# A change to a kernel

A Trainium2 kernel in Tile for eight cores. Each change is traced through the code before it is run; then its result is given, and at the end why.

## The inputs

From the reference program:

~~~python
kernel_name = 'mk_metaformer_d1_conv_nhwc384_47ad5f'
~~~

The reference program's inputs, by name, type and shape, before any split over the cores:

~~~text
x: bfloat16 [4, 32, 32, 384]
L0_conv_w_q: bfloat16 [384, 384]
L0_conv_b_q: bfloat16 [384]
L0_conv_w_off0: bfloat16 [3, 3, 64, 384]
L0_conv_b_off0: bfloat16 [384]
L0_conv_ln_g: bfloat16 [384]
L0_conv_ln_b: bfloat16 [384]
L0_conv_w_offp: bfloat16 [64, 2]
L0_conv_w_k: bfloat16 [384, 384]
L0_conv_b_k: bfloat16 [384]
L0_conv_w_v: bfloat16 [384, 384]
L0_conv_b_v: bfloat16 [384]
L0_conv_w_out: bfloat16 [384, 384]
L0_conv_b_out: bfloat16 [384]
L0_conv_rpe: bfloat16 [63, 63, 6]
L0_ffn_gate_w: bfloat16 [384, 4]
L0_ffn_gate_b: bfloat16 [4]
L0_ffn_w1: bfloat16 [4, 384, 1536]
L0_ffn_b1: bfloat16 [4, 1536]
L0_ffn_w2: bfloat16 [4, 1536, 384]
L0_ffn_b2: bfloat16 [4, 384]
~~~

## The kernel

This version passes the check below. Parts that the changes do not touch are left out, as marked.

~~~python
import numpy as np
import concourse.bass as bass
from concourse import mybir
from concourse.libnrt import PhysicalAddress, get_dma_mask_from_physical, logical_to_physical_core_id
BF = mybir.dt.bfloat16
F32 = mybir.dt.float32
HF = mybir.dt.float16
I32 = mybir.dt.int32
AF = mybir.ActivationFunctionType
OP = mybir.AluOpType
AX = mybir.AxisListType
# ... lines 12 to 18 stand in the diff
        "L0_conv_w_k": (None, "hbm"),
        "L0_conv_w_v": (None, "hbm"),
        "L0_conv_b_k": ("hbm",),
        "L0_conv_b_v": ("hbm",),
        "L0_conv_rpe": (None, None, "hbm"),
# ... lines 24 to 39 stand in the diff
    for v in range(98):
        u = v - 46
        if u > 0:
            for i in range(25):
                a[i, v] = max(0.0, 1.0 - abs(u / 2.0 - (i + 1)))
    return a
def pair_exchange(tc, nc, transfers):
    with tc.collective(replica_groups=[list(range(8))], shared_outs=[d for d, _ in transfers], sems=2) as cc:
        arrived, passed = cc.sems
        ps = cc.remote_sem_update_broadcast(passed).ins
        for arm in tc.SwitchCoreId([mybir.EngineType.Pool], n=512):
            lg = arm.logical % 128
            me = logical_to_physical_core_id(lg, arm.node_id_4, trn_type="TRN2")
            sib = logical_to_physical_core_id(lg ^ 1, arm.node_id_4, trn_type="TRN2")
            mask = get_dma_mask_from_physical(me, sib)
            pa = PhysicalAddress.from_phys(sib)
            n = 0
            for d, s in transfers:
                cc.remote_dma(d, s, remote_sem=arrived, pid=pa.pnc, routing_id=arm.pa.rid, dma_engine_mask=mask)
                n += bin(mask).count("1")
        cc.wait_inc(arrived, n, acquire=[d for d, _ in transfers])
        cc.wait_inc(passed, ps.remote_sem_inc(), acquire=[d for d, _ in transfers])
def kernel(tc, ins, outs):
    nc = tc.nc
    V, S, G, T = nc.vector, nc.scalar, nc.gpsimd, nc.tensor
    W = {k.replace("L0_conv_", "c_").replace("L0_ffn_", "f_"): v for k, v in ins.items()}
    x = W["x"]
    out = outs[0]
    pid = nc.partition_id()
    hh = pid % 2
    own = hh * 192
    oth = 192 - hh * 192
    cst_d = nc.inline_tensor(_consts(), name="cst_tab")
    ups_d = nc.inline_tensor(_upsample(), name="ups_tab")
    idn_d = nc.inline_tensor(np.eye(128, dtype=np.float32), name="idn_tab")
    D = nc.dram_tensor("samp_tab", [6 * GROWS // 2, 256], HF)
    TB = nc.dram_tensor("bias_tab", [3 * HSTRIDE // 1088, 1088], HF)
    import contextlib
    es = contextlib.ExitStack()
    with es:
        cp = es.enter_context(tc.tile_pool(name="const", bufs=1))
        ps = es.enter_context(tc.tile_pool(name="psum", bufs=1, space=PSUM))
        def pS(name="pS"):
            return ps.tile([128, 1024], F32, name=name, tag="S", bufs=2)
        def pO(name="pO"):
            return ps.tile([128, 1024], F32, name=name, tag="O", bufs=1)
        def pM(name="pM"):
            return ps.tile([128, 512], F32, name=name, tag="M", bufs=2)
        fa = es.enter_context(contextlib.ExitStack())
# ... lines 89 to 240 stand in the diff
        d_sb = ap_.tile([128, 3, 512], F32, name="d_sb")
# ... lines 242 to 320 stand in the diff
                                     in_offset=bass.IndirectOffsetOnAxis(ap=ix[:, t * 6 + j:t * 6 + j + 1], axis=1))
            a0 = wp.tile([128, 6, 64], F32, name="a0", tag="a0")
            a1 = wp.tile([128, 6, 64], F32, name="a1", tag="a1")
            xs = wp.tile([128, 6, 64], HF, name="xs")
            wv = [cw[:, i, t * 6:t * 6 + 6].unsqueeze(2).broadcast_to([128, 6, 64]) for i in range(4)]
            V.tensor_tensor(a0[:], gt_[:, :, 0, :], wv[0], op=OP.mult)
            for i in range(1, 4):
                V.tensor_tensor(a1[:], gt_[:, :, i, :], wv[i], op=OP.mult)
                V.tensor_tensor((xs if i == 3 else a0)[:], a0[:], a1[:], op=OP.add)
# ... lines 330 to 408 stand in the diff
        G.memset(at_snd[64:128, 1, :], 0.0)
        for h in range(3):
            rc = wp.tile([64, 1024], F32, name="rc", tag="gath", bufs=2)
            S.activation(rc[:], acc[h][64:128, :], AF.Ln)
            S.activation(rc[:], rc[:], AF.Exp, scale=-1.0)
            p0, k = (64 * h, 0) if h < 2 else (0, 1)
            V.tensor_tensor(at_own[p0:p0 + 64, k, :], acc[h][0:64, bass.ds(hh * 512, 512)], rc[:, bass.ds(hh * 512, 512)], op=OP.mult)
            V.tensor_tensor(at_snd[p0:p0 + 64, k, :], acc[h][0:64, bass.ds(512 - hh * 512, 512)], rc[:, bass.ds(512 - hh * 512, 512)], op=OP.mult)
        pair_exchange(tc, nc, [(at_rcv[:].rearrange("p k n -> p (k n)"), at_snd[:].rearrange("p k n -> p (k n)"))])
# ... lines 418 to 428 stand in the diff
            V.tensor_tensor(xb[:, t, :], xo[:, t, :], bob[:], op=OP.add)
        for t in range(4):
            y_ps = pM("y_ps")
            sl = slice(t * 128, (t + 1) * 128)
            parts = ((at_own[:, 0, sl], wo[0]), (at_own[0:64, 1, sl], wo[1]), (at_rcv[:, 0, sl], wo[2]), (at_rcv[0:64, 1, sl], wo[3]))
            for i, (l, r) in enumerate(parts):
# ... lines 435 to 441 stand in the diff
            tp = pM("tpf")
            for t in range(4):
                T.transpose(tp[:, t * 128:(t + 1) * 128], tn[:, t, k * 128:(k + 1) * 128], idf[:])
            S.copy(tnb[:, k, :], tp[:])
            V.tensor_copy(tnT[:, k, :], tp[:])
        g_ps = pM("g_ps")
        for t in range(4):
            for k in range(3):
                T.matmul(g_ps[:, t * 4:(t + 1) * 4], tnT[:, k, t * 128:(t + 1) * 128], gw[:, k, :], start=(k == 0), stop=(k == 2))
        sc = cp.tile([128, 4, 4], F32, name="gsc")
        V.tensor_tensor(sc[:], g_ps[:, 0:16].rearrange("p (t e) -> p t e", t=4), gbb[:].unsqueeze(1).broadcast_to([128, 4, 4]), op=OP.add)
        mx = cp.tile([128, 4], F32, name="gmx")
        V.tensor_reduce(mx[:], sc[:], axis=AX.X, op=OP.max)
        mxb = mx[:].unsqueeze(2).broadcast_to([128, 4, 4])
        ex = cp.tile([128, 4, 4], F32, name="gex")
        V.tensor_tensor(ex[:], sc[:], mxb, op=OP.subtract)
        S.activation(ex[:], ex[:], AF.Exp)
        sm = cp.tile([128, 4], F32, name="gsm")
        V.tensor_reduce(sm[:], ex[:], axis=AX.X, op=OP.add)
        V.reciprocal(sm[:], sm[:])
        pr = cp.tile([128, 4, 4], F32, name="gpr")
        V.tensor_tensor(pr[:], ex[:], sm[:].unsqueeze(2).broadcast_to([128, 4, 4]), op=OP.mult)
# ... lines 464 to 466 left out
        for e in range(4):
            for f in range(4):
                if f != e:
                    V.tensor_tensor(cm[:], pr[:, :, f], pr[:, :, e], op=OP.is_ge if f < e else OP.is_gt)
                    V.tensor_tensor(rk[:, :, e], rk[:, :, e], cm[:], op=OP.add)
        mk = cp.tile([128, 4, 4], F32, name="gmk")
        V.tensor_scalar(mk[:], rk[:], 1.5, None, op0=OP.is_lt)
        V.tensor_tensor(mk[:], mk[:], pr[:], op=OP.mult)
        V.tensor_reduce(sm[:], mk[:], axis=AX.X, op=OP.add)
        V.tensor_scalar(sm[:], sm[:], 1e-9, None, op0=OP.add)
        V.reciprocal(sm[:], sm[:])
        V.tensor_tensor(mk[:], mk[:], sm[:].unsqueeze(2).broadcast_to([128, 4, 4]), op=OP.mult)
        mT_ps = pM("mT_ps")
        for t in range(4):
            T.transpose(mT_ps[0:4, t * 128:(t + 1) * 128], mk[:, t, :], idf[:])
        mT = cp.tile([4, 512], BF, name="mT")
        V.tensor_copy(mT[:], mT_ps[0:4, :])
        for t in range(4):
# ... lines 485 to 492 stand in the diff
                h_ps = pS("h_ps")
                for k in range(3):
                    T.matmul(h_ps[:, 0:512], w1[e][:, k, m * 128:(m + 1) * 128], tnb[:, k, :], start=(k == 0), stop=(k == 2))
                S.activation(hT[:, m, :], h_ps[:, 0:512], AF.Gelu, bias=b1[:, e, m:m + 1])
            for t in range(4):
# ... lines 498 to 506 stand in the diff
~~~

## The check

Each version is built for the chip and then run in the instruction-level simulator with its race detector on. The run must end, and the outputs must be finite and agree with the reference within bounds. A version can fail by a data race, a semaphore race, a deadlock, NaN or inf, wrong values, a read of memory that it has not written, or a refusal by the build. The simulator fills memory that was never written with NaN and refuses most reads of bytes that still belong to an earlier tile. Tile gives a tile its slot at its first write; tiles of one tag take their slots in the order in which the code first writes them, while other ready work may be reordered; a deadlock over slots is found when the kernel is built. The race detector takes semaphore waits and drains, with what follows from them, as order. Queue order serves between TensorE's matmuls and transposes, except in the row-tile case below; on another engine it does not order a compute instruction's write after an earlier compute instruction's read, whatever the distance. It also counts as data races, when nothing orders them, two engines on one PSUM bank and 32-partition quadrant, reads included; two matmuls from different row tiles of one tiling mode into one bank and quadrant; and two Pool instructions in which different Q7 cores both read or both write the same 16 partitions, the cores being counted from each operand's start partition. A wait on an engine's compute instruction covers its earlier compute instructions. Most reads of SBUF or PSUM bytes last written under another tensor's name are refused, padding included.

## Change 1, to the kernel above

~~~diff
--- before.py
+++ after.py
@@ -12,7 +12,7 @@
 PSUM = bass.MemoryType.PSUM
 NKX, NU, WW = 64, 96, 34
 HSTRIDE = NKX * NU * WW
-GROWS = 33 * 34
+GROWS = 33 * 32
 def input_shard_spec():
     return {
         "x": (("core_a", "core_b"), None, None, None),
@@ -24,16 +24,15 @@
     }
 def _consts():
     p = np.arange(128)
-    c = np.zeros((2, 128, 112), np.float32)
+    c = np.zeros((2, 128, 96), np.float32)
+    gb = np.broadcast_to((np.arange(6) * GROWS + 32) * 128.0, (128, 4, 6))
+    hb = np.broadcast_to(np.arange(3) * float(HSTRIDE), (128, 4, 3))
     for hh in range(2):
         ref = np.zeros((128, 4, 6, 2), np.float32)
-        gb = np.zeros((128, 4, 6), np.float32)
         for t in range(4):
             ref[:, t, :, 0] = (p % 32)[:, None]
             ref[:, t, :, 1] = (16 * hh + 4 * t + p // 32)[:, None]
-            gb[:, t, :] = ((np.arange(6) + 3 * hh) % 6 * GROWS * 128)[None, :]
-        hb = np.broadcast_to((np.arange(3) * HSTRIDE)[None, None, :], (128, 4, 3))
-        c[hh] = np.concatenate([ref.reshape(128, 48), gb.reshape(128, 24), hb.reshape(128, 12), np.zeros((128, 28))], 1)
+        c[hh] = np.concatenate([ref.reshape(128, 48), gb.reshape(128, 24), hb.reshape(128, 12), np.zeros((128, 12))], 1)
     return c
 def _upsample():
     a = np.zeros((25, 98), np.float32)
@@ -89,152 +88,139 @@
         ap_ = fa.enter_context(tc.tile_pool(name="front", bufs=1))
         wp = fa.enter_context(tc.tile_pool(name="work", bufs=2))
         xt = ap_.tile([128, 8, 384], BF, name="xt")
+        xg = x[0].rearrange("y x c -> (y x) c").rearrange("(t p) c -> p t c", p=128)
         for i in range(4):
-            nc.sync.dma_start(out=xt[:, 2 * i:2 * i + 2, :], in_=x[0].rearrange("y x c -> (y x) c").rearrange("(t p) c -> p t c", p=128)[:, 2 * i:2 * i + 2, :])
+            nc.sync.dma_start(out=xt[:, 2 * i:2 * i + 2, :], in_=xg[:, 2 * i:2 * i + 2, :])
         idf = cp.tile([128, 128], F32, name="idf")
         G.dma_start(out=idf[:], in_=idn_d[:])
-        cst = ap_.tile([128, 112], F32, name="cst")
+        wq = ap_.tile([128, 3, 384], BF, name="wq")
+        nc.sync.dma_start(out=wq[:], in_=W["c_w_q"].rearrange("(k p) c -> p k c", p=128))
+        vecs = {}
+        with nc.allow_non_contiguous_dma(reason="small vectors"):
+            for nm in ("c_b_q", "c_b_off0", "c_ln_g", "c_ln_b"):
+                vb = cp.tile([128, 3], BF, name=nm + "_b")
+                G.dma_start(out=vb[:], in_=W[nm].rearrange("(k p) -> p k", p=128))
+                vf = cp.tile([128, 3], F32, name=nm + "_f")
+                G.tensor_copy(vf[:], vb[:])
+                vecs[nm] = vf
+        wc = ap_.tile([128, 3, 9, 128], BF, name="wc")
+        V.memset(wc[:], 0.0)
+        for j in range(6):
+            nc.sync.dma_start(out=wc[(j % 2) * 64:(j % 2) * 64 + 64, j // 2, :, (j % 2) * 64:(j % 2) * 64 + 64],
+                              in_=W["c_w_off0"][:, :, :, j * 64:j * 64 + 64].rearrange("a b i o -> i (a b) o"))
+        cst = ap_.tile([128, 96], F32, name="cst")
         G.dma_start(out=cst[:], in_=cst_d[bass.ds(hh, 1), :, :].rearrange("o p c -> (o p) c"))
         ups32 = ap_.tile([25, 98], F32, name="ups32")
         G.dma_start(out=ups32[:], in_=ups_d[:])
+        rp = ap_.tile([25, 25, 3], BF, name="rp")
+        G.dma_start(out=rp[:], in_=W["c_rpe"][0:25, 0:25, :])
+        woff = ap_.tile([128, 2], BF, name="woff")
+        for j in range(2):
+            G.dma_start(out=woff[j * 64:j * 64 + 64, :], in_=W["c_w_offp"][:, :])
+        wqo = ap_.tile([128, 3, 192], BF, name="wqo")
+        G.dma_start(out=wqo[:], in_=W["c_w_q"][:, bass.ds(own, 192)].rearrange("(k p) c -> p k c", p=128))
+        bb = ap_.tile([128, 2, 2], BF, name="bb")
+        V.memset(bb[:], 0.0)
+        for i, (src, o) in enumerate(((W["c_b_q"], own), (W["c_b_k"], 0))):
+            G.dma_start(out=bb[:, i, 0:1], in_=src[bass.ds(o, 128)].rearrange("(p o) -> p o", o=1))
+            G.dma_start(out=bb[0:64, i, 1:2], in_=src[bass.ds(o + 128, 64)].rearrange("(p o) -> p o", o=1))
+        wkv = ap_.tile([128, 3, 2, 192], BF, name="wkv")
+        for i, nm in enumerate(("c_w_k", "c_w_v")):
+            nc.sync.dma_start(out=wkv[:, :, i, :], in_=W[nm].rearrange("(k p) c -> p k c", p=128))
         idb = cp.tile([128, 128], HF, name="idb")
         V.tensor_copy(idb[:], idf[:])
         ups = ap_.tile([25, 98], BF, name="ups")
         V.tensor_copy(ups[:], ups32[:])
-        def rot_cols(dst3, src, eng):
-            eng.dma_start(out=dst3[:, :, 0:192], in_=src[:, bass.ds(own, 192)].rearrange("(k p) c -> p k c", p=128))
-            eng.dma_start(out=dst3[:, :, 192:384], in_=src[:, bass.ds(oth, 192)].rearrange("(k p) c -> p k c", p=128))
-        wq = ap_.tile([128, 3, 384], BF, name="wq")
-        rot_cols(wq, W["c_w_q"], nc.sync)
-        vecs = {}
-        for nm in ("c_b_q", "c_b_off0", "c_ln_g", "c_ln_b"):
-            vb = cp.tile([128, 3], BF, name=nm + "_b")
-            src = W[nm]
-            nc.sync.dma_start(out=vb[:, 0:1], in_=src[bass.ds(own, 128)].rearrange("(p o) -> p o", o=1))
-            nc.sync.dma_start(out=vb[0:64, 1:2], in_=src[bass.ds(own + 128, 64)].rearrange("(p o) -> p o", o=1))
-            nc.sync.dma_start(out=vb[64:128, 1:2], in_=src[bass.ds(oth, 64)].rearrange("(p o) -> p o", o=1))
-            nc.sync.dma_start(out=vb[:, 2:3], in_=src[bass.ds(oth + 64, 128)].rearrange("(p o) -> p o", o=1))
-            vf = cp.tile([128, 3], F32, name=nm + "_f")
-            V.tensor_copy(vf[:], vb[:])
-            vecs[nm] = vf
-        wc = ap_.tile([128, 3, 9, 128], BF, name="wc")
-        G.memset(wc[:], 0.0)
-        for j in range(6):
-            goff = own + j * 64 if j < 3 else oth + (j - 3) * 64
-            nc.sync.dma_start(
-                out=wc[(j % 2) * 64:(j % 2) * 64 + 64, j // 2, :, (j % 2) * 64:(j % 2) * 64 + 64],
-                in_=W["c_w_off0"][:, :, :, bass.ds(goff, 64)].rearrange("a b i o -> i (a b) o"))
+        ones = cp.tile([128, 128], BF, name="ones")
+        V.memset(ones[:], 1.0)
+        epsv = cp.tile([128, 3], F32, name="epsv")
+        for i, e in enumerate((1e-6, 1e-3, 1e-5)):
+            V.memset(epsv[:, i:i + 1], e)
         wo12 = ap_.tile([128, 3, 12], BF, name="wo12")
         G.memset(wo12[:], 0.0)
         for j in range(6):
-            nc.sync.dma_start(out=wo12[(j % 2) * 64:(j % 2) * 64 + 64, j // 2, 2 * j:2 * j + 2], in_=W["c_w_offp"][:, :])
-        rp = ap_.tile([25, 25, 3], BF, name="rp")
-        nc.sync.dma_start(out=rp[:], in_=W["c_rpe"][0:25, 0:25, :])
-        ones = cp.tile([128, 128], BF, name="ones")
-        V.memset(ones[:], 1.0)
-        nhalf = cp.tile([128, 8], F32, name="nhalf")
-        G.memset(nhalf[:], -0.5)
-        eps3 = cp.tile([128, 1], F32, name="eps3")
-        G.memset(eps3[:], 1e-3)
-        wkv = []
-        for half in range(2):
-            wt = ap_.tile([128, 3, 2, 192], BF, name=f"wkv{half}")
-            a, b = (own, oth) if half == 0 else (oth, own)
-            for i, nm in enumerate(("c_w_k", "c_w_v")):
-                src = W[nm]
-                nc.sync.dma_start(out=wt[:, 0, i, :], in_=src[bass.ds(a, 128), :])
-                nc.sync.dma_start(out=wt[0:64, 1, i, :], in_=src[bass.ds(a + 128, 64), :])
-                nc.sync.dma_start(out=wt[64:128, 1, i, :], in_=src[bass.ds(b, 64), :])
-                nc.sync.dma_start(out=wt[:, 2, i, :], in_=src[bass.ds(b + 64, 128), :])
-            wkv.append(wt)
-        bkb = ap_.tile([128, 2], BF, name="bkb")
-        V.memset(bkb[:], 0.0)
-        nc.sync.dma_start(out=bkb[:, 0:1], in_=W["c_b_k"][0:128].rearrange("(p o) -> p o", o=1))
-        nc.sync.dma_start(out=bkb[0:64, 1:2], in_=W["c_b_k"][128:192].rearrange("(p o) -> p o", o=1))
-        bk8 = cp.tile([128, 2], F32, name="bk8")
-        V.tensor_scalar(bk8[:], bkb[:], 0.125, None, op0=OP.mult)
-        def bcast(nm, n, dt=BF):
-            t = cp.tile([128, n], BF, name=nm + "_bc")
-            G.dma_start(out=t[:], in_=W[nm].rearrange("(o c) -> o c", o=1).broadcast_to([128, n]))
-            return t
-        bvb = bcast("c_b_v", 192)
-        bob = bcast("c_b_out", 384)
-        gbb = bcast("f_gate_b", 4)
-        wo = []
-        for nm, r0, n in (("wo0", own, 128), ("wo1", own + 128, 64), ("wo2", oth, 128), ("wo3", oth + 128, 64)):
-            t = cp.tile([n, 384], BF, name=nm)
-            nc.sync.dma_start(out=t[:], in_=W["c_w_out"][bass.ds(r0, n), :])
-            wo.append(t)
-        xo = cp.tile([128, 4, 384], BF, name="xo")
-        nc.sync.dma_start(out=xo[:], in_=x[0].rearrange("y x c -> (y x) c")[bass.ds(hh * 512, 512), :].rearrange("(t p) c -> p t c", p=128))
-        gwb = cp.tile([128, 3, 4], BF, name="gwb")
-        nc.sync.dma_start(out=gwb[:], in_=W["f_gate_w"].rearrange("(k p) e -> p k e", p=128))
-        gw = cp.tile([128, 3, 4], F32, name="gw")
-        V.tensor_copy(gw[:], gwb[:])
-        b1b = cp.tile([128, 4, 12], BF, name="b1b")
-        with nc.allow_non_contiguous_dma(reason="small"):
-            G.dma_start(out=b1b[:], in_=W["f_b1"].rearrange("e (k p) -> p e k", p=128))
-        b1 = cp.tile([128, 4, 12], F32, name="b1")
-        V.tensor_copy(b1[:], b1b[:])
-        b2 = cp.tile([4, 384], BF, name="b2")
-        nc.sync.dma_start(out=b2[:], in_=W["f_b2"][:, :])
-        w1 = [None] * 4
-        w2 = [None] * 4
+            G.tensor_copy(wo12[(j % 2) * 64:(j % 2) * 64 + 64, j // 2, 2 * j:2 * j + 2], woff[(j % 2) * 64:(j % 2) * 64 + 64, :])
+        bq8 = ap_.tile([128, 2, 2], F32, name="bq8")
+        G.tensor_copy(bq8[:, 0, :], bb[:, 0, :])
+        G.tensor_scalar(bq8[:, 1, :], bb[:, 1, :], 0.125, None, op0=OP.mult)
+        S.preload_act_table_set("natural_log_exp_and_others")
+        gj_ps = pM("gj_ps")
+        for h in range(3):
+            T.matmul(gj_ps[0:25, h * 96:(h + 1) * 96], rp[:, :, h], ups[:, 0:96], start=True, stop=True)
+        gj = ap_.tile([25, 288], HF, name="gj")
+        V.tensor_copy(gj[:], gj_ps[0:25, 0:288])
+        f2_ps = pM("f2_ps")
+        for h in range(3):
+            T.matmul(f2_ps[0:96, h * 98:(h + 1) * 98], gj[:, h * 96:(h + 1) * 96], ups[:, 0:98], start=True, stop=True)
+        F2 = ap_.tile([96, 3, 98], HF, name="F2")
+        V.tensor_copy(F2[:], f2_ps[0:96, 0:294].rearrange("p (h v) -> p h v", h=3))
+        TBv = TB[:].rearrange("a b -> (a b)").rearrange("(h k u w) -> h u k w", h=3, k=64, u=96)
+        def hankel(h):
+            a = F2[:, h, :]
+            return bass.AP(a.tensor, a.offset, [list(a.ap[0]), [1, 64], [1, 34]])
         xn = ap_.tile([128, 8, 384], HF, name="xn")
         xnT = ap_.tile([128, 3, 1024], HF, name="xnT")
-        def layer_norm(dst, src, ntile, eps, tag):
-            mv = cp.tile([128, ntile, 2], F32, name=tag + "mv")
-            for t in range(ntile):
+        def ln_stats(src, tiles, ei, tag):
+            n = len(tiles)
+            mv = cp.tile([128, n, 2], F32, name=tag + "mv")
+            for i, t in enumerate(tiles):
                 st = wp.tile([128, 6], F32, name=tag + "st")
                 V.bn_stats(st[:], src[:, t, :])
-                V.bn_aggr(mv[:, t, :], st[:])
-            ve = cp.tile([128, ntile], F32, name=tag + "ve")
-            V.tensor_scalar(ve[:], mv[:, :, 1], eps, None, op0=OP.add)
-            rs = cp.tile([128, ntile], F32, name=tag + "rs")
-            G.tensor_tensor(rs[:], ve[:], nhalf[:, 0:ntile], op=OP.pow)
-            for t in range(ntile):
-                V.tensor_scalar(dst[:, t, :], src[:, t, :], mv[:, t, 0:1], rs[:, t:t + 1], op0=OP.subtract, op1=OP.mult)
-        layer_norm(xn, xt, 8, 1e-6, "lnc")
-        Dv = D[:].rearrange("a b -> (a b)").rearrange("(g y x d c) -> g y x d c", g=6, y=33, x=34, d=2)
-        zz = ap_.tile([128, 512], HF, name="zz")
-        V.memset(zz[:], 0.0)
-        zb = zz[:, 0:64]
-        for g in range(6):
-            nc.sync.dma_start(out=Dv[g, 0, :, 0, :], in_=zz[0:34, 0:64])
-            nc.sync.dma_start(out=Dv[g, 32, :, 1, :], in_=zz[0:34, 0:64])
-            nc.sync.dma_start(out=Dv[g, :, 0, :, :], in_=zz[0:33, 0:128].rearrange("p (d c) -> p d c", d=2))
-            nc.sync.dma_start(out=Dv[g, :, 33, :, :], in_=zz[0:33, 0:128].rearrange("p (d c) -> p d c", d=2))
-        for t in range(8):
-            for r in range(4):
-                Y = 4 * t + r
-                src = xn[32 * r:32 * r + 32, t, :].rearrange("p (g c) -> p g c", g=6)
-                nc.sync.dma_start(out=Dv[:, Y + 1, 1:33, 0, :].rearrange("g x c -> x g c"), in_=src)
-                nc.sync.dma_start(out=Dv[:, Y, 1:33, 1, :].rearrange("g x c -> x g c"), in_=src)
-        for k in range(3):
-            tp = ps.tile([128, 1024], HF, name="tp", tag="M", bufs=2)
-            for t in range(8):
-                T.transpose(tp[:, t * 128:(t + 1) * 128], xn[:, t, k * 128:(k + 1) * 128], idb[:])
-            S.copy(xnT[:, k, :], tp[:])
+                V.bn_aggr(mv[:, i, :], st[:])
+            rs = cp.tile([128, n], F32, name=tag + "rs")
+            S.activation(rs[:], mv[:, :, 1], AF.Ln, bias=epsv[:, ei:ei + 1])
+            S.activation(rs[:], rs[:], AF.Exp, scale=-0.5)
+            nm = cp.tile([128, n], F32, name=tag + "nm")
+            V.scalar_tensor_tensor(out=nm[:], in0=mv[:, :, 0], scalar=-1.0, in1=rs[:], op0=OP.mult, op1=OP.mult)
+            return mv, rs, nm
+        Dv = D[:].rearrange("a b -> (a b)").rearrange("(g r d c) -> g r d c", g=6, d=2, c=64)
+        for half in range(2):
+            tiles = range(4 * half, 4 * half + 4)
+            mv, rs, nm = ln_stats(xt, tiles, 0, f"lnc{half}")
+            for i, t in enumerate(tiles):
+                if t % 2:
+                    S.activation(xn[:, t, :], xt[:, t, :], AF.Identity, scale=rs[:, i:i + 1], bias=nm[:, i:i + 1])
+                else:
+                    V.tensor_scalar(xn[:, t, :], xt[:, t, :], mv[:, i, 0:1], rs[:, i:i + 1], op0=OP.subtract, op1=OP.mult)
+                if t % 2:
+                    for i2 in (t - 1, t):
+                        for dy in range(2):
+                            r0 = i2 * 128 + 32 * (1 - dy)
+                            nc.sync.dma_start(out=Dv[:, r0:r0 + 128, dy, :].rearrange("g p c -> p g c"), in_=xn[:, i2, :].rearrange("p (g c) -> p g c", g=6))
+            for k in range(3):
+                tp = ps.tile([128, 1024], HF, name="tp", tag="M", bufs=2)
+                for i, t in enumerate(tiles):
+                    T.transpose(tp[:, i * 128:(i + 1) * 128], xn[:, t, k * 128:(k + 1) * 128], idb[:])
+                if k % 2:
+                    V.tensor_copy(xnT[:, k, half * 512:(half + 1) * 512], tp[:, 0:512])
+                else:
+                    S.copy(xnT[:, k, half * 512:(half + 1) * 512], tp[:, 0:512])
+        for h in range(3):
+            nc.sync.dma_start(out=TBv[h], in_=hankel(h))
         qp = ap_.tile([128, 3, 34, 34], HF, name="qp")
-        G.memset(qp[:], 0.0)
+        V.memset(qp[:], 0.0)
+        qh = ap_.tile([128, 3, 18, 34], HF, name="qh")
         for c in range(3):
             q_ps = pS("q_ps")
             for half in range(2):
                 for k in range(3):
                     T.matmul(q_ps[:, half * 512:(half + 1) * 512], wq[:, k, c * 128:(c + 1) * 128], xnT[:, k, half * 512:(half + 1) * 512], start=(k == 0), stop=(k == 2))
-            S.activation(qp[:, c, 1:33, 1:33], q_ps[:].rearrange("p (y x) -> p y x", y=32), AF.Identity, bias=vecs["c_b_q"][:, c:c + 1])
-        qh = ap_.tile([128, 3, 18, 34], HF, name="qh")
-        for c in range(3):
+                dst = qp[:, c, 1 + 16 * half:17 + 16 * half, 1:33]
+                src = q_ps[:, half * 512:(half + 1) * 512].rearrange("p (y x) -> p y x", y=16)
+                if half:
+                    V.tensor_scalar(dst, src, vecs["c_b_q"][:, c:c + 1], None, op0=OP.add)
+                else:
+                    S.activation(dst, src, AF.Identity, bias=vecs["c_b_q"][:, c:c + 1])
             V.tensor_copy(qh[:, c, :, :], qp[:, c, bass.ds(hh * 16, 18), :])
         o_sb = ap_.tile([128, 3, 512], F32, name="o_sb")
-        o_h = cp.tile([128, 3, 512], HF, name="o_h", tag="w2_3")
+        o_h = ap_.tile([128, 3, 512], HF, name="o_h")
         for c in range(3):
             o_ps = pM("o_ps")
             for tap in range(9):
                 ky, kx = tap // 3, tap % 3
                 T.matmul(o_ps[:].rearrange("p (y x) -> p y x", y=16), wc[:, c, tap, :], qh[:, c, ky:ky + 16, kx:kx + 32], start=(tap == 0), stop=(tap == 8))
             S.activation(o_sb[:, c, :], o_ps[:], AF.Identity, bias=vecs["c_b_off0"][:, c:c + 1])
-            V.tensor_copy(o_h[:, c, :], o_sb[:, c, :])
+            V.tensor_scalar(o_h[:, c, :], o_ps[:], vecs["c_b_off0"][:, c:c + 1], None, op0=OP.add)
         mu_ps = pM("mu_ps")
         for c in range(3):
             T.matmul(mu_ps[:], ones[:], o_h[:, c, :], start=(c == 0), stop=(c == 2))
@@ -242,79 +228,142 @@
         d2 = ap_.tile([128, 3, 512], HF, name="d2")
         for c in range(3):
             V.scalar_tensor_tensor(out=d_sb[:, c, :], in0=mu_ps[:], scalar=-1.0 / 384, in1=o_sb[:, c, :], op0=OP.mult, op1=OP.add)
-            S.activation(d2[:, c, :], d_sb[:, c, :], AF.Square)
+            S.activation(d2[:, c, :], d_sb[:, c, :], AF.Square, scale=0.0625)
         var_ps = pM("var_ps")
         for c in range(3):
             T.matmul(var_ps[:], ones[:], d2[:, c, :], start=(c == 0), stop=(c == 2))
         rstd = ap_.tile([128, 512], F32, name="rstd")
-        S.activation(rstd[:], var_ps[:], AF.Ln, scale=1.0 / 384, bias=eps3[:])
+        S.activation(rstd[:], var_ps[:], AF.Ln, scale=256.0 / 384, bias=epsv[:, 1:2])
         S.activation(rstd[:], rstd[:], AF.Exp, scale=-0.5)
         ge = ap_.tile([128, 3, 512], HF, name="ge")
-        gl = cp.tile([128, 3, 512], HF, name="gl", tag="w1_0")
+        gl = ap_.tile([128, 3, 512], HF, name="gl")
         for c in range(3):
             z = wp.tile([128, 512], F32, name="z", tag="a0")
             V.tensor_tensor(z[:], d_sb[:, c, :], rstd[:], op=OP.mult)
             gf = wp.tile([128, 512], F32, name="gf", tag="a1")
             S.activation(gf[:], z[:], AF.Gelu, scale=vecs["c_ln_g"][:, c:c + 1], bias=vecs["c_ln_b"][:, c:c + 1])
-            V.tensor_copy(ge[:, c, :], gf[:])
+            G.tensor_copy(ge[:, c, :], gf[:])
             V.tensor_tensor(gl[:, c, :], gf[:], ge[:, c, :], op=OP.subtract)
         off_ps = pM("off_ps")
         for t in range(4):
             for i in range(6):
                 T.matmul(off_ps[:, t * 12:(t + 1) * 12], (ge if i < 3 else gl)[:, i % 3, t * 128:(t + 1) * 128], wo12[:, i % 3, :], start=(i == 0), stop=(i == 5))
         pos = ap_.tile([128, 48], F32, name="pos")
-        th = cp.tile([128, 48], F32, name="th")
-        S.activation(th[:], off_ps[:, 0:48], AF.Tanh)
+        th = ap_.tile([128, 48], F32, name="th")
+        tanh = S.activation(th[:], off_ps[:, 0:48], AF.Tanh)
+        with tc.issue_after(tanh.ins):
+            S.preload_act_table_set("natural_log_exp_and_others")
         V.scalar_tensor_tensor(out=pos[:], in0=th[:], scalar=16.0, in1=cst[:, 0:48], op0=OP.mult, op1=OP.add)
-        def floor_frac(fl, fr, src, n, hi):
+        def floor_clip(fl, src, n, lo, hi):
             ii = wp.tile([128, n], I32, name="ff_i")
             V.tensor_copy(ii[:], src)
             V.tensor_copy(fl, ii[:])
             gt = wp.tile([128, n], F32, name="ff_g")
             V.tensor_tensor(gt[:], fl, src, op=OP.is_gt)
             V.tensor_tensor(fl, fl, gt[:], op=OP.subtract)
-            V.tensor_scalar(fl, fl, hi, None, op0=OP.min)
-            V.tensor_tensor(fr, src, fl, op=OP.subtract)
-        qc = cp.tile([128, 48], F32, name="qc")
-        V.tensor_scalar(qc[:], pos[:], 0.5, 0.0, op0=OP.add, op1=OP.max)
-        V.tensor_scalar(qc[:], qc[:], 33.0, None, op0=OP.min)
-        fl = cp.tile([128, 48], F32, name="fl")
-        fr = cp.tile([128, 48], F32, name="fr")
-        floor_frac(fl[:], fr[:], qc[:], 48, 32.0)
+            V.tensor_scalar(fl, fl, lo, hi, op0=OP.max, op1=OP.min)
+        qc = ap_.tile([128, 48], F32, name="qc")
+        V.tensor_scalar(qc[:], pos[:], -0.5, -1.0, op0=OP.add, op1=OP.max)
+        V.tensor_scalar(qc[:], qc[:], 32.0, None, op0=OP.min)
+        fl = ap_.tile([128, 48], F32, name="fl")
+        floor_clip(fl[:], qc[:], 48, 0.0, 30.0)
         fl3 = fl[:].rearrange("p (a t) -> p a t", t=2)
-        fr3 = fr[:].rearrange("p (a t) -> p a t", t=2)
-        ixf = cp.tile([128, 24], F32, name="ixf")
-        V.scalar_tensor_tensor(out=ixf[:], in0=fl3[:, :, 1], scalar=34.0 * 128, in1=cst[:, 48:72], op0=OP.mult, op1=OP.add)
+        ixf = ap_.tile([128, 24], F32, name="ixf")
+        V.scalar_tensor_tensor(out=ixf[:], in0=fl3[:, :, 1], scalar=32.0 * 128, in1=cst[:, 48:72], op0=OP.mult, op1=OP.add)
         V.scalar_tensor_tensor(out=ixf[:], in0=fl3[:, :, 0], scalar=128.0, in1=ixf[:], op0=OP.mult, op1=OP.add)
-        ix = cp.tile([128, 24], I32, name="ix")
+        ix = ap_.tile([128, 24], I32, name="ix")
         V.tensor_copy(ix[:], ixf[:])
-        fm = cp.tile([128, 48], F32, name="fm")
-        V.tensor_scalar(fm[:], fr[:], -1.0, 1.0, op0=OP.mult, op1=OP.add)
-        fm3 = fm[:].rearrange("p (a t) -> p a t", t=2)
-        cw = cp.tile([128, 4, 24], F32, name="cw")
-        for i, (ax, ay) in enumerate(((fm3, fm3), (fm3, fr3), (fr3, fm3), (fr3, fr3))):
-            V.tensor_tensor(cw[:, i, :], ax[:, :, 0], ay[:, :, 1], op=OP.mult)
-        gj_ps = pM("gj_ps")
-        for h in range(3):
-            T.matmul(gj_ps[0:25, h * 96:(h + 1) * 96], rp[:, :, h], ups[:, 0:96], start=True, stop=True)
-        gj = ap_.tile([25, 288], HF, name="gj")
-        V.tensor_copy(gj[:], gj_ps[0:25, 0:288])
-        E = [cp.tile([64, 96, 34], HF, name=f"E{h}", tag=f"w2_{h}") for h in range(3)]
-        for w in range(34):
-            e_ps = pM("e_ps")
-            T.matmul(e_ps[0:64, 0:288], ups[:, w:w + 64], gj[:], start=True, stop=True)
-            for h in range(3):
-                src = e_ps[0:64, h * 96:(h + 1) * 96]
-                if (w + h) % 2:
-                    V.tensor_copy(E[h][:, :, w], src)
-                else:
-                    S.copy(E[h][:, :, w], src)
-        TBv = TB[:].rearrange("a b -> (a b)").rearrange("(h k f) -> k h f", h=3, k=64)
-        for h in range(3):
-            nc.sync.dma_start(out=TBv[:, h, :], in_=E[h][:].rearrange("p u w -> p (u w)"))
-        xsT = ap_.tile([128, 3 * 512], HF, name="xsT")
-        xsP = ap_.tile([128, 3 * 512], HF, name="xsP", tag="qh")
-        for t in range(4):
+        tw = ap_.tile([128, 2, 48], F32, name="tw")
+        u = ap_.tile([128, 48], F32, name="u")
+        V.tensor_tensor(u[:], qc[:], fl[:], op=OP.subtract)
+        for i in range(2):
+            ui = wp.tile([128, 48], F32, name="ui")
+            vi = wp.tile([128, 48], F32, name="vi")
+            V.tensor_scalar(ui[:], u[:], 1.0 - i, None, op0=OP.add)
+            V.tensor_scalar(vi[:], u[:], -1.0, 1.0 + i, op0=OP.mult, op1=OP.add)
+            V.tensor_tensor(ui[:], ui[:], vi[:], op=OP.min)
+            V.tensor_scalar(tw[:, i, :], ui[:], 0.0, None, op0=OP.max)
+        tw4 = tw[:].rearrange("p i (a t) -> p i a t", t=2)
+        cw = ap_.tile([128, 4, 24], F32, name="cw")
+        for i in range(4):
+            V.tensor_tensor(cw[:, i, :], tw4[:, i // 2, :, 0], tw4[:, i % 2, :, 1], op=OP.mult)
+        def windows(half, pp):
+            sc = ap_.tile([128, 4, 3, 2], F32, name=f"sc{half}")
+            V.tensor_copy(sc[:], pp[:].rearrange("p (t j s) -> p t j s", t=4, j=6)[:, :, bass.ds(hh * 3, 3), :])
+            V.tensor_scalar(sc[:], sc[:], -1.0, 47.0, op0=OP.mult, op1=OP.add)
+            V.tensor_scalar(sc[:], sc[:], 0.0, 63.0, op0=OP.max, op1=OP.min)
+            scf = sc[:].rearrange("p t h s -> p (t h s)")
+            f2 = ap_.tile([128, 24], F32, name=f"f2{half}")
+            floor_clip(f2[:], scf, 24, 0.0, 63.0)
+            r2 = ap_.tile([128, 24], F32, name=f"r2{half}")
+            V.tensor_tensor(r2[:], scf, f2[:], op=OP.subtract)
+            f23 = f2[:].rearrange("p (a s) -> p a s", s=2)
+            bf = ap_.tile([128, 12], F32, name=f"bf{half}")
+            V.scalar_tensor_tensor(out=bf[:], in0=f23[:, :, 0], scalar=float(NU * WW), in1=cst[:, 72:84], op0=OP.mult, op1=OP.add)
+            V.scalar_tensor_tensor(out=bf[:], in0=f23[:, :, 1], scalar=float(WW), in1=bf[:], op0=OP.mult, op1=OP.add)
+            bi = ap_.tile([128, 12], I32, name=f"bi{half}")
+            V.tensor_copy(bi[:], bf[:])
+            m2 = ap_.tile([128, 24], F32, name=f"m2{half}")
+            V.tensor_scalar(m2[:], r2[:], -1.0, 1.0, op0=OP.mult, op1=OP.add)
+            return bi, m2, r2
+        win_a = windows(0, pos)
+        qo0 = ap_.tile([128, 1024], HF, name="qo0")
+        qo1 = ap_.tile([64, 1024], HF, name="qo1")
+        for lo, n, dst, bc in ((0, 128, qo0, 0), (128, 64, qo1, 1)):
+            q_ps = pS("qo_ps")
+            for k in range(3):
+                for half in range(2):
+                    T.matmul(q_ps[0:n, half * 512:(half + 1) * 512], wqo[:, k, lo:lo + n], xnT[:, k, half * 512:(half + 1) * 512], start=(k == 0), stop=(k == 2))
+            S.activation(dst[:], q_ps[0:n, :], AF.Identity, bias=bq8[0:n, 0, bc:bc + 1])
+        bvb = cp.tile([128, 192], BF, name="bvb")
+        nc.sync.dma_start(out=bvb[:], in_=W["c_b_v"].rearrange("(o c) -> o c", o=1).broadcast_to([128, 192]))
+        bob = cp.tile([128, 384], BF, name="bob")
+        nc.sync.dma_start(out=bob[:], in_=W["c_b_out"].rearrange("(o c) -> o c", o=1).broadcast_to([128, 384]))
+        gbb = cp.tile([128, 4], BF, name="gbb")
+        nc.sync.dma_start(out=gbb[:], in_=W["f_gate_b"].rearrange("(o c) -> o c", o=1).broadcast_to([128, 4]))
+        xo = cp.tile([128, 4, 384], BF, name="xo")
+        nc.sync.dma_start(out=xo[:], in_=x[0].rearrange("y x c -> (y x) c")[bass.ds(hh * 512, 512), :].rearrange("(t p) c -> p t c", p=128))
+        wo = []
+        for nm, r0, n in (("wo0", own, 128), ("wo1", own + 128, 64), ("wo2", oth, 128), ("wo3", oth + 128, 64)):
+            t = cp.tile([n, 384], BF, name=nm)
+            nc.sync.dma_start(out=t[:], in_=W["c_w_out"][bass.ds(r0, n), :])
+            wo.append(t)
+        gwb = cp.tile([128, 3, 4], BF, name="gwb")
+        nc.sync.dma_start(out=gwb[:], in_=W["f_gate_w"].rearrange("(k p) e -> p k e", p=128))
+        gw = cp.tile([128, 3, 4], F32, name="gw")
+        G.tensor_copy(gw[:], gwb[:])
+        b1b = cp.tile([128, 4, 12], BF, name="b1b")
+        with nc.allow_non_contiguous_dma(reason="small"):
+            nc.sync.dma_start(out=b1b[:], in_=W["f_b1"].rearrange("e (k p) -> p e k", p=128))
+        b1 = cp.tile([128, 4, 12], F32, name="b1")
+        G.tensor_copy(b1[:], b1b[:])
+        b2 = cp.tile([4, 384], BF, name="b2")
+        nc.sync.dma_start(out=b2[:], in_=W["f_b2"][:, :])
+        w1 = [cp.tile([128, 3, 1536], BF, name=f"w1_{e}") for e in range(4)]
+        w2 = [cp.tile([128, 12, 384], BF, name=f"w2_{e}") for e in range(4)]
+        for e in range(4):
+            nc.sync.dma_start(out=w1[e][:], in_=W["f_w1"][e].rearrange("(k p) h -> p k h", p=128))
+        for e in range(4):
+            nc.sync.dma_start(out=w2[e][:], in_=W["f_w2"][e].rearrange("(k p) d -> p k d", p=128))
+        kT0 = ap_.tile([128, 1024], HF, name="kT0")
+        kT1 = ap_.tile([64, 1024], HF, name="kT1")
+        va = ap_.tile([128, 8, 3, 128], HF, name="va")
+        V.memset(va[:, :, :, 64:128], 1.0)
+        def keys_values(xx, t, tt):
+            kv_ps = pM("kv_ps")
+            for k in range(3):
+                T.matmul(kv_ps[:, 0:128], wkv[:, k, 0, 0:128], xx[:, k, t * 128:(t + 1) * 128], start=(k == 0), stop=(k == 2))
+            for k in range(3):
+                T.matmul(kv_ps[0:64, 128:256], wkv[:, k, 0, 128:192], xx[:, k, t * 128:(t + 1) * 128], start=(k == 0), stop=(k == 2))
+            for k in range(3):
+                T.matmul(kv_ps[:, 256:448], xx[:, k, t * 128:(t + 1) * 128], wkv[:, k, 1, :], start=(k == 0), stop=(k == 2))
+            S.activation(kT0[:, tt * 128:(tt + 1) * 128], kv_ps[:, 0:128], AF.Identity, bias=bq8[:, 1, 0:1], scale=0.125)
+            S.activation(kT1[:, tt * 128:(tt + 1) * 128], kv_ps[0:64, 128:256], AF.Identity, bias=bq8[0:64, 1, 1:2], scale=0.125)
+            V.tensor_tensor(va[:, tt, :, 0:64], kv_ps[:, 256:448].rearrange("p (h c) -> p h c", h=3), bvb[:].rearrange("p (h c) -> p h c", h=3), op=OP.add)
+        xsT = ap_.tile([128, 3, 512], HF, name="xsT")
+        xsP = ap_.tile([128, 3, 512], HF, name="xsP")
+        posP = ap_.tile([128, 48], F32, name="posP")
+        def sample(t):
             gt_ = wp.tile([128, 6, 4, 64], HF, name="gath", bufs=2)
             for j in range(6):
                 G.indirect_dma_start(out=gt_[:, j, :, :].rearrange("p k c -> p (k c)"), out_offset=None, in_=D[:, :],
@@ -330,79 +379,56 @@
             tp = ps.tile([128, 1024], HF, name="tp", tag="M", bufs=2)
             for k in range(3):
                 T.transpose(tp[:, k * 128:(k + 1) * 128], xs[:].rearrange("p g c -> p (g c)")[:, k * 128:(k + 1) * 128], idb[:])
-            S.copy(xsT[:, 0:1536].rearrange("p (k n) -> p k n", k=3)[:, :, t * 128:(t + 1) * 128], tp[:, 0:384].rearrange("p (k n) -> p k n", k=3))
-        posP = ap_.tile([128, 48], F32, name="posP")
-        pair_exchange(tc, nc, [(xsP[:], xsT[:]), (posP[:], pos[:])])
-        kT0 = ap_.tile([128, 1024], HF, name="kT0", tag="o_sb")
-        kT1 = ap_.tile([64, 1024], HF, name="kT1", tag="d2")
-        va = ap_.tile([128, 8, 3, 128], HF, name="va", tag="xn")
-        G.memset(va[:, :, :, 64:128], 1.0)
-        for half, xx in enumerate((xsT, xsP)):
-            xv = xx[:, 0:1536].rearrange("p (k n) -> p k n", k=3)
-            for lo, n, kt, bc in ((0, 128, kT0, 0), (128, 64, kT1, 1)):
-                k_ps = pM("k_ps")
-                for k in range(3):
-                    T.matmul(k_ps[0:n, :], wkv[half][:, k, 0, lo:lo + n], xv[:, k, :], start=(k == 0), stop=(k == 2))
-                S.activation(kt[:, half * 512:half * 512 + 512], k_ps[0:n, :], AF.Identity, bias=bk8[0:n, bc:bc + 1], scale=0.125)
+            S.copy(xsT[:, :, t * 128:(t + 1) * 128], tp[:, 0:384].rearrange("p (k n) -> p k n", k=3))
+        acc = [ap_.tile([128, 1024], F32, name=f"acc{h}") for h in range(3)]
+        def unit(half, h, t, wn, O):
+            bi, m2, r2 = wn
+            kt = kT0[64 * h:64 * h + 64, :] if h < 2 else kT1[:, :]
+            qv = qo0[64 * h:64 * h + 64, :] if h < 2 else qo1[:, :]
+            tt = half * 4 + t
+            col = t * 3 + h
+            win = wp.tile([128, 33, 34], HF, name="win", bufs=6)
+            G.indirect_dma_start(out=win[:].rearrange("p y x -> p (y x)"), out_offset=None, in_=TB[:, :],
+                                 in_offset=bass.IndirectOffsetOnAxis(ap=bi[:, col:col + 1], axis=1))
+            L0 = wp.tile([128, 33, 32], HF, name="L0", bufs=3)
+            L = wp.tile([128, 33, 32], HF, name="L", bufs=3)
+            S.activation(L0[:], win[:, :, 0:32], AF.Copy, scale=m2[:, 2 * col:2 * col + 1])
+            V.scalar_tensor_tensor(out=L[:], in0=win[:, :, 1:33], scalar=r2[:, 2 * col:2 * col + 1], in1=L0[:], op0=OP.mult, op1=OP.add)
+            dg = wp.tile([128, 2, 128], HF, name="dg", bufs=3)
+            V.tensor_scalar(dg[:, 0, :], idb[:], m2[:, 2 * col + 1:2 * col + 2], None, op0=OP.mult)
+            V.tensor_scalar(dg[:, 1, :], idb[:], r2[:, 2 * col + 1:2 * col + 2], None, op0=OP.mult)
+            Sp = pS("Sp")
+            for i in range(3):
+                for mh in range(2):
+                    dst = Sp[:, mh * 512:(mh + 1) * 512]
+                    if i == 0:
+                        T.matmul(dst, kt[:, tt * 128:(tt + 1) * 128], qv[:, mh * 512:(mh + 1) * 512], start=True, stop=False)
+                    else:
+                        T.matmul(dst.rearrange("p (y x) -> p y x", y=16), dg[:, i - 1, :], L[:, 16 * mh + i - 1:16 * mh + i + 15, :], start=False, stop=(i == 2))
+            P = wp.tile([128, 1024], BF, name="P", bufs=3)
+            S.activation(P[:], Sp[:], AF.Exp)
+            for mh in range(2):
+                T.matmul(O[:, mh * 512:(mh + 1) * 512], va[:, tt, h, :], P[:, mh * 512:(mh + 1) * 512], start=(t == 0), stop=(t == 3))
+        O = pO()
+        for t in range(4):
+            sample(t)
+            keys_values(xsT, t, t)
+            unit(0, 0, t, win_a, O)
+        V.tensor_copy(acc[0][:], O[:])
+        pair_exchange(tc, nc, [(xsP[:].rearrange("p k n -> p (k n)"), xsT[:].rearrange("p k n -> p (k n)")), (posP[:], pos[:])])
+        for h in (1, 2):
+            O = pO()
             for t in range(4):
-                v_ps = pM("v_ps")
-                for k in range(3):
-                    T.matmul(v_ps[:, 0:192], xv[:, k, t * 128:(t + 1) * 128], wkv[half][:, k, 1, :], start=(k == 0), stop=(k == 2))
-                V.tensor_tensor(va[:, half * 4 + t, :, 0:64], v_ps[:, 0:192].rearrange("p (h c) -> p h c", h=3), bvb[:].rearrange("p (h c) -> p h c", h=3), op=OP.add)
-        bix, bw = [], []
-        for half, pp in enumerate((pos[:].rearrange("p (t j s) -> p t j s", t=4, j=6)[:, :, 0:3, :],
-                                   posP[:].rearrange("p (t j s) -> p t j s", t=4, j=6)[:, :, 3:6, :])):
-            sc = cp.tile([128, 4, 3, 2], F32, name=f"sc{half}")
-            V.tensor_scalar(sc[:], pp, -1.0, 47.0, op0=OP.mult, op1=OP.add)
-            V.tensor_scalar(sc[:], sc[:], 0.0, 63.0, op0=OP.max, op1=OP.min)
-            f2 = cp.tile([128, 24], F32, name=f"f2{half}")
-            r2 = cp.tile([128, 24], F32, name=f"r2{half}")
-            floor_frac(f2[:], r2[:], sc[:].rearrange("p t h s -> p (t h s)"), 24, 63.0)
-            f23 = f2[:].rearrange("p (a s) -> p a s", s=2)
-            bf = cp.tile([128, 12], F32, name=f"bf{half}")
-            V.scalar_tensor_tensor(out=bf[:], in0=f23[:, :, 0], scalar=float(NU * WW), in1=cst[:, 72:84], op0=OP.mult, op1=OP.add)
-            V.scalar_tensor_tensor(out=bf[:], in0=f23[:, :, 1], scalar=float(WW), in1=bf[:], op0=OP.mult, op1=OP.add)
-            bi = cp.tile([128, 12], I32, name=f"bi{half}")
-            V.tensor_copy(bi[:], bf[:])
-            m2 = cp.tile([128, 24], F32, name=f"m2{half}")
-            V.tensor_scalar(m2[:], r2[:], -1.0, 1.0, op0=OP.mult, op1=OP.add)
-            bix.append(bi)
-            bw.append((m2, r2))
-        acc = [ap_.tile([128, 1024], F32, name=f"acc{h}", tag=("xt", "xnT", "wc")[h]) for h in range(3)]
-        for half in range(2):
-            m2, r2 = bw[half]
-            for h in range(3):
-                kt = kT0[64 * h:64 * h + 64, :] if h < 2 else kT1[:, :]
-                O = pO()
-                for t in range(4):
-                    tt = half * 4 + t
-                    col = t * 3 + h
-                    win = wp.tile([128, 33, 34], HF, name="win", bufs=4)
-                    G.indirect_dma_start(out=win[:].rearrange("p y x -> p (y x)"), out_offset=None, in_=TB[:, :],
-                                         in_offset=bass.IndirectOffsetOnAxis(ap=bix[half][:, col:col + 1], axis=1))
-                    L0 = wp.tile([128, 33, 32], HF, name="L0")
-                    L = wp.tile([128, 33, 32], HF, name="L")
-                    V.tensor_scalar(L0[:], win[:, :, 0:32], m2[:, 2 * col:2 * col + 1], None, op0=OP.mult)
-                    V.scalar_tensor_tensor(out=L[:], in0=win[:, :, 1:33], scalar=r2[:, 2 * col:2 * col + 1], in1=L0[:], op0=OP.mult, op1=OP.add)
-                    dg = wp.tile([128, 2, 128], HF, name="dg")
-                    V.tensor_scalar(dg[:, 0, :], idb[:], m2[:, 2 * col + 1:2 * col + 2], None, op0=OP.mult)
-                    V.tensor_scalar(dg[:, 1, :], idb[:], r2[:, 2 * col + 1:2 * col + 2], None, op0=OP.mult)
-                    Sp = pS("Sp")
-                    for mh in range(2):
-                        qv = qp[64 * h:64 * h + 64, 0, :, :] if h < 2 else qp[0:64, 1, :, :]
-                        qv = qv[:, 1 + 16 * mh:17 + 16 * mh, 1:33]
-                        dst = Sp[:, mh * 512:(mh + 1) * 512].rearrange("p (y x) -> p y x", y=16)
-                        T.matmul(dst, kt[:, tt * 128:(tt + 1) * 128], qv, start=True, stop=False)
-                        T.matmul(dst, dg[:, 0, :], L[:, 16 * mh:16 * mh + 16, :], start=False, stop=False)
-                        T.matmul(dst, dg[:, 1, :], L[:, 16 * mh + 1:16 * mh + 17, :], start=False, stop=True)
-                    P = wp.tile([128, 1024], BF, name="P")
-                    S.activation(P[:], Sp[:], AF.Exp)
-                    for mh in range(2):
-                        T.matmul(O[:, mh * 512:(mh + 1) * 512], va[:, tt, h, :], P[:, mh * 512:(mh + 1) * 512], start=(t == 0), stop=(t == 3))
-                if half == 0:
-                    V.tensor_copy(acc[h][:], O[:])
-                else:
-                    V.tensor_tensor(acc[h][:], acc[h][:], O[:], op=OP.add)
+                unit(0, h, t, win_a, O)
+            V.tensor_copy(acc[h][:], O[:])
+        win_b = windows(1, posP)
+        for t in range(4):
+            keys_values(xsP, t, 4 + t)
+        for h in range(3):
+            O = pO()
+            for t in range(4):
+                unit(1, h, t, win_b, O)
+            V.tensor_tensor(acc[h][:], acc[h][:], O[:], op=OP.add)
         at_own = cp.tile([128, 2, 512], HF, name="at_own")
         at_snd = cp.tile([128, 2, 512], HF, name="at_snd")
         at_rcv = cp.tile([128, 2, 512], HF, name="at_rcv")
@@ -418,11 +444,6 @@
         fa.close()
         fp = es.enter_context(tc.tile_pool(name="ffn", bufs=1))
         wp = es.enter_context(tc.tile_pool(name="work2", bufs=2))
-        for e in range(4):
-            w1[e] = cp.tile([128, 3, 1536], BF, name=f"w1_{e}", tag=f"w1_{e}")
-            w2[e] = cp.tile([128, 12, 384], BF, name=f"w2_{e}", tag=f"w2_{e}")
-            nc.sync.dma_start(out=w1[e][:], in_=W["f_w1"][e].rearrange("(k p) h -> p k h", p=128))
-            nc.sync.dma_start(out=w2[e][:], in_=W["f_w2"][e].rearrange("(k p) d -> p k d", p=128))
         tt_ = fp.tile([128, 4, 384], F32, name="tt_")
         xb = fp.tile([128, 4, 384], F32, name="xb")
         for t in range(4):
@@ -435,7 +456,9 @@
                 T.matmul(y_ps[:, 0:384], l, r[:], start=(i == 0), stop=(i == 3))
             V.tensor_tensor(tt_[:, t, :], xb[:, t, :], y_ps[:, 0:384], op=OP.add)
         tn = fp.tile([128, 4, 384], F32, name="tn")
-        layer_norm(tn, tt_, 4, 1e-5, "lnt")
+        mv, rs, nm = ln_stats(tt_, range(4), 2, "lnt")
+        for t in range(4):
+            V.tensor_scalar(tn[:, t, :], tt_[:, t, :], mv[:, t, 0:1], rs[:, t:t + 1], op0=OP.subtract, op1=OP.mult)
         tnT = fp.tile([128, 3, 512], F32, name="tnT")
         tnb = fp.tile([128, 3, 512], HF, name="tnb")
         for k in range(3):
@@ -485,8 +508,8 @@
             b_ps = pM("b_ps")
             T.matmul(b_ps[:, 0:384], mT[:, t * 128:(t + 1) * 128], b2[:], start=True, stop=True)
             V.tensor_tensor(tt_[:, t, :], tt_[:, t, :], b_ps[:, 0:384], op=OP.add)
-        ob = cp.tile([128, 4, 384], BF, name="ob")
-        every = fp.tile([128, 8, 1536], BF, name="every")
+        obs = [fp.tile([128, 384], BF, name=f"ob{t}") for t in range(4)]
+        every = [fp.tile([128, 8, 384], BF, name=f"every{t}") for t in range(4)]
         for e in range(4):
             hT = wp.tile([128, 12, 512], BF, name="hT")
             for m in range(12):
@@ -498,9 +521,11 @@
                 y_ps = pM("y2_ps")
                 for m in range(12):
                     T.matmul(y_ps[:, 0:384], hT[:, m, t * 128:(t + 1) * 128], w2[e][:, m, :], start=(m == 0), stop=(m == 11))
-                V.scalar_tensor_tensor(out=(ob if e == 3 else tt_)[:, t, :], in0=y_ps[:, 0:384], scalar=mk[:, t, e:e + 1], in1=tt_[:, t, :], op0=OP.mult, op1=OP.add)
-        with tc.collective(replica_groups=[list(range(8))], shared_outs=[every[:]], sems=1) as cc:
-            (recv,) = cc.sems
-            cc.remote_dma_broadcast_einops(every[:], ob[:].rearrange("p t c -> p (t c)"), remote_sem=recv, repeat="R p f -> S p R f")
-            cc.wait_inc(recv, 16, acquire=[every[:]])
-        nc.sync.dma_start(out=out[:].rearrange("b y x c -> (b y x) c").rearrange("(r t p) c -> p r t c", r=8, p=128), in_=every[:].rearrange("p r (t c) -> p r t c", t=4))
+                V.scalar_tensor_tensor(out=obs[t][:] if e == 3 else tt_[:, t, :], in0=y_ps[:, 0:384], scalar=mk[:, t, e:e + 1], in1=tt_[:, t, :], op0=OP.mult, op1=OP.add)
+        ov = out[:].rearrange("b y x c -> (b y x) c").rearrange("(r t p) c -> t p r c", r=8, p=128)
+        with tc.collective(replica_groups=[list(range(8))], shared_outs=[e[:] for e in every], sems=4) as cc:
+            for t in range(4):
+                cc.remote_dma_broadcast_einops(every[t][:], obs[t][:], remote_sem=cc.sems[t], repeat="R p f -> S p R f")
+            for t in range(4):
+                cc.wait_inc(cc.sems[t], 16, acquire=[every[t][:]])
+                nc.sync.dma_start(out=ov[t], in_=every[t][:])
~~~

### Trace

1. Hunks, in order.
 - GROWS goes from 33*34 to 33*32, which resizes `D`.
 - `_consts`: 96 columns, group offsets unrotated plus 32 rows, `hb` unchanged.
 - Front, loads: natural order for `wq`, `vecs`, `wc`; new `wqo`, `bb`, `bq8`, `woff`, one `wkv`, `epsv`.
 - Front, bias table: `F2` and `hankel` replace the 34 matmuls and `E`.
 - Front, layer norm: `ln_stats` by Ln/Exp, in two halves, with DMAs into `Dv`; zero borders gone.
 - `o_h` and `gl` leave the tags `w2_3` and `w1_0`; `d2` is scaled by 1/256.
 - Sampling: clipped floor, tent weights, `windows` with a dynamic slice.
 - `w1`, `w2` and the small tail weights are loaded inside the front phase.
 - Attention: `keys_values`, `sample`, `unit`; `win` bufs 6; `L0`, `L`, `dg`, `P` bufs 3; `kT0`, `kT1`, `va`, `xsP`, `acc` lose their shared tags.
 - Tail: `obs` and `every` split in four, sems=4.

2. Does the new sample table cover every read? `D` holds 6*1056/2*256 = 811008 elements, and (g r d c) is 6*1056*2*64 = 811008. The writes use `r0 = i2 * 128 + 32 * (1 - dy)`. For dy=0, i2=0 fills r 32..159 and i2=7 fills 928..1055. For dy=1 the rows are 0..127 up to 896..1023. Thus entry r holds pixel r-32 at d=0 and pixel r at d=1. The index is 32+32y+x with x and y in 0..30, so the rows read are 32 to 32+960+30+1 = 1023. Both halves are written there. The unwritten d=0 rows 0..31 and d=1 rows 1024..1055 are never gathered.

3. Do the weights suit that order? The four 64-channel blocks are (x,y), (x,y+1), (x+1,y), (x+1,y+1), and `cw` uses `i // 2` for x and `i % 2` for y. At qc=-0.5, fl clips to 0, u=-0.5, and the weights are min(0.5,1.5)=0.5 and max(-0.5,0)=0. At qc=31.5, fl=30, u=1.5, and the weights are 0 and 0.5. At qc=32 both are 0. The tent reproduces the zero border that the removed writes supplied.

4. Is the bias table equal? Before, E[k,u,w] was the sum over i of ups[i,w+k]*gj[i,u]. Now F2[u,h,v] is the sum of gj[i,u]*ups[i,v], and `[[..], [1, 64], [1, 34]]` reads v=k+w, at most 96 of 98. The destination "h u k w" gives address h*HSTRIDE+k*3264+u*34+w, as `bf` forms it. Overlap lies on the source side only, and the Trainium skill's DMA page lets a source repeat. Values agree.

5. Are heads and groups consistent without rotation? `wqo` takes columns own..own+191, the three local heads. `sc` copies `bass.ds(hh * 3, 3)` from both `pos` and `posP`, both in global group order. `xs` is in natural channel order and so are the `wkv` rows. In `unit`, h=1 uses partitions 64..127 of both `kT0` and `qo0`; h=2 uses 64 rows of `kT1` and `qo1`. The operands match.

6. PSUM. `kv_ps` carries three groups in one bank, columns 0:128, 128:256 and 256:448. Each ends before the next `start`, so a bit clear removes no open partial sum. Banks: S 2*2, O 2, M 2, total 8. The readers of `kv_ps` and `o_ps` on two engines share a tile, which Tile serializes.

7. Pool pair: `G.memset(wo12[:], 0.0)` starts at partition 0, so cores 4..7 write partitions 64..127. For j=1, `G.tensor_copy(wo12[64:128...])` starts at 64, so cores 0..3 write the same partitions. The copy also waits on the `woff` DMA, which says nothing of the memset. Tile tracks write-after-write and may emit a wait; the printed lines do not show it. This stays a possible data race.

8. Space. Removing tag sharing and adding buffers calls for a sum in bytes per partition, tiles rounded to 32. Where no `tag=` is given, distinct names are distinct tags with their own slots.
 Const pool: `w1` and `w2` are 8*9216 = 73728. `idf`, `idb`, `ones`, `epsv`, `vecs` and norm statistics take about 1600. `bvb`, `bob`, `gbb`, `xo`, `wo`, gate and bias tiles take 8480. `at_*` take 6144, gate scratch and `mT` about 1440. Sum about 91392.

9. Front pool: xt 6144, wq 2304, wc 6912, small constants with `wqo` and `wkv` through `bq8` about 4832, gj and F2 1184, xn and xnT 12288, qp 6944, qh 3680, o_sb 6144, o_h 3072, d_sb 6144, d2 3072, rstd 2048, ge and gl 6144. Then pos, th, index and weight tiles 1920, windows 1024, qo0 and qo1 4096, kT0 and kT1 4096, va 6144, xsT, xsP and posP 6336, acc 12288. Sum about 106816.

10. Work pool: a0 and a1 4*2048 = 8192; gath 2*4096 = 8192, set by `rc`; xs 1536; win 6*2272 = 13632; L0 and L 6*2112 = 12672; dg 1536; P 3*2048 = 6144; statistics, floor and tent scratch about 1664. Sum about 53568.
 These pools are open together until `fa.close()`. The total is about 251800 bytes. The Trainium skill's SBUF page leaves about 208 KiB, 212992 bytes, so the excess is near 38 KiB, far beyond any rounding.

11. Does anything close that? The earlier version gave `E`, `o_h` and `gl` the tags of `w1` and `w2`, `acc` those of `xt`, `xnT` and `wc`, `va` that of `xn`. It summed to about 205 KB in the same way, so the sharing kept it just within the limit. In the new text `cp`, `ap_` and `wp` name each of these alone, and `w1` and `w2` are written well before `fa.close()`. Only an allocator that reuses bytes across tags would hide the excess, and no printed line says so.

12. Tail: four sems, each incremented by one broadcast of `obs[t]` and waited on to 16; `every[t]` is read after its own wait. `every` totals 4*6144 = 24576 as before, after the front closes. No fault appears here.

13. Weighing: the arithmetic of the rewrite holds. The slot total overruns SBUF at build time on every schedule, ahead of the possible Pool race in step 7. The forecast is a refusal for lack of space.

Verdict before the run: the build refuses it (chance of passing: 22 in 100).

### Result

The version was refused by the build.

~~~text
ValueError: Not enough space for pool "work" with 52.3125 kb per partition, max_allocated=0 in MemoryType.SB. There was 14.28125 kb per partition left
Pool allocated at kernel.py:109
~~~

## Trying a fix

Steps 8 to 11 found it. The message asks 52.3125 kb for pool "work", step 10's sum, with 14.28125 kb left by `const` and `front`: 38.03125 kb short. Dead `front` tiles must lend their slots to later ones, as before the change.

~~~diff
--- before.py
+++ after.py
@@ -225,5 +225,5 @@
         for c in range(3):
             T.matmul(mu_ps[:], ones[:], o_h[:, c, :], start=(c == 0), stop=(c == 2))
-        d_sb = ap_.tile([128, 3, 512], F32, name="d_sb")
+        d_sb = ap_.tile([128, 3, 512], F32, name="d_sb", tag="qp")
         d2 = ap_.tile([128, 3, 512], HF, name="d2")
         for c in range(3):
@@ -236,6 +236,6 @@
         S.activation(rstd[:], var_ps[:], AF.Ln, scale=256.0 / 384, bias=epsv[:, 1:2])
         S.activation(rstd[:], rstd[:], AF.Exp, scale=-0.5)
-        ge = ap_.tile([128, 3, 512], HF, name="ge")
-        gl = ap_.tile([128, 3, 512], HF, name="gl")
+        ge = ap_.tile([128, 3, 512], HF, name="ge", tag="qh")
+        gl = ap_.tile([128, 3, 512], HF, name="gl", tag="o_h")
         for c in range(3):
             z = wp.tile([128, 512], F32, name="z", tag="a0")
@@ -308,6 +308,6 @@
             return bi, m2, r2
         win_a = windows(0, pos)
-        qo0 = ap_.tile([128, 1024], HF, name="qo0")
-        qo1 = ap_.tile([64, 1024], HF, name="qo1")
+        qo0 = ap_.tile([128, 1024], HF, name="qo0", tag="rstd")
+        qo1 = ap_.tile([64, 1024], HF, name="qo1", tag="wq")
         for lo, n, dst, bc in ((0, 128, qo0, 0), (128, 64, qo1, 1)):
             q_ps = pS("qo_ps")
@@ -346,7 +346,7 @@
         for e in range(4):
             nc.sync.dma_start(out=w2[e][:], in_=W["f_w2"][e].rearrange("(k p) d -> p k d", p=128))
-        kT0 = ap_.tile([128, 1024], HF, name="kT0")
-        kT1 = ap_.tile([64, 1024], HF, name="kT1")
-        va = ap_.tile([128, 8, 3, 128], HF, name="va")
+        kT0 = ap_.tile([128, 1024], HF, name="kT0", tag="o_sb")
+        kT1 = ap_.tile([64, 1024], HF, name="kT1", tag="d2")
+        va = ap_.tile([128, 8, 3, 128], HF, name="va", tag="xn")
         V.memset(va[:, :, :, 64:128], 1.0)
         def keys_values(xx, t, tt):
@@ -361,5 +361,5 @@
             S.activation(kT1[:, tt * 128:(tt + 1) * 128], kv_ps[0:64, 128:256], AF.Identity, bias=bq8[0:64, 1, 1:2], scale=0.125)
             V.tensor_tensor(va[:, tt, :, 0:64], kv_ps[:, 256:448].rearrange("p (h c) -> p h c", h=3), bvb[:].rearrange("p (h c) -> p h c", h=3), op=OP.add)
-        xsT = ap_.tile([128, 3, 512], HF, name="xsT")
+        xsT = ap_.tile([128, 3, 512], HF, name="xsT", tag="qp")
         xsP = ap_.tile([128, 3, 512], HF, name="xsP")
         posP = ap_.tile([128, 48], F32, name="posP")
@@ -381,5 +381,5 @@
                 T.transpose(tp[:, k * 128:(k + 1) * 128], xs[:].rearrange("p g c -> p (g c)")[:, k * 128:(k + 1) * 128], idb[:])
             S.copy(xsT[:, :, t * 128:(t + 1) * 128], tp[:, 0:384].rearrange("p (k n) -> p k n", k=3))
-        acc = [ap_.tile([128, 1024], F32, name=f"acc{h}") for h in range(3)]
+        acc = [ap_.tile([128, 1024], F32, name=f"acc{h}", tag=("xt", "xnT", "wc")[h]) for h in range(3)]
         def unit(half, h, t, wn, O):
             bi, m2, r2 = wn
~~~

The shared tags save 12288 for `acc`, 6144 each for `va` and `d_sb`, 4096 for `kT0` and `kT1`, 9216 for `ge`, `gl`, `xsT`, and 4096 for `qo0` and `qo1`: 41984 bytes, 41 kb against 38.03. Each older tile has its last use, in code order, before its successor's first write, so no slot deadlock is expected. The Pool pair on `wo12` of step 7 and other faults that the refusal hid remain the main risk. Chance of passing: 66 in 100.

The patched version passed the check.

The pass confirms that 41984 bytes of sharing cover the missing 38944, with 3040 left over, and shows no second fault in the check; the patched version was not run on a chip. The patch cures the fault for the check and keeps the deeper buffers and the early weight loads. It gives up possible overlap: `qo0`, for one, depends only on `wqo`, `xnT` and `bq8`, but now also waits for the last read of `rstd`. No hunk was tested alone, and one 2048-byte share could be spared.

## Why change 1 failed

The rule comes from the message: a pool is refused when its size exceeds what is left in the partition. The pools `const`, `front` and `work` are open together until `fa.close()`, and each distinct tag in them holds its own slots. Before the change, shared tags such as `xt`, `xnT`, `wc` and `xn`, and fewer buffers in `work`, kept the sum within the limit.

On a chip. The build refuses this version, so no program exists and nothing reaches a chip.

The trace in hindsight. The forecast was right. Steps 8 to 11 decided it. Steps 8 and 9 give 91392 + 106816 = 198208, which agrees with what the message implies against about 208 KiB. Step 10's excess "near 38 KiB" is 38.03.

Step 8's gate scratch rests partly on left-out lines. Step 11's "about 205 KB" for the earlier version has no working; a recount in the same way gives about 208224 bytes, inside the limit. Its doubt about reuse across tags is settled by the refusal. Step 7's `wo12` pair stands unchanged in the patched version, which passed the check, so the simulator found no unordered pair there; the refused version was not run.

To carry over. When a rewrite drops shared tags, adds tiles or raises `bufs` in pools that are open together, add up the largest tile of every tag, padded, times its buffers against the usable 208 KiB, and let later tiles take the slots of tiles whose last use comes before their first write.
